# Transformer layer with causal attention and a top-2 mixture-of-experts feed-forward

A Trainium2 kernel in raw Bass, and a series of changes to it. Each change is traced through the code, then its result is given.

The kernel builds one list, `SCHED`, of parts, and every engine walks that list in order and runs the branches that concern it. PE makes scores, value products, projections and expert products in PSUM, using two pairs `sc`, three rotating auxiliary banks `aux` and the accumulator `ov`; Act and the Vector engine evacuate them, and Pool or the Vector engine masks the diagonal blocks. Token rows are scattered by indirect DMA from `xrow` into expert slots in `xs`, which clear parts first fill with zeros and spare destinations; expert results go back to `ys` by sends on six lanes. Semaphores order the engines and transfers against each other, and the tables `AUXI`, `PAIRI`, `D_AFTER`, `A_AFTER`, `SELS` and `CLEARS` derive the awaited counts from positions in `SCHED`.

## The inputs

The reference program's inputs, by name, type and shape:

~~~text
L0_attn_x: float32 [4, 1024, 128]
L0_attn_w_qkv: float32 [128, 384]
L0_attn_w_proj: float32 [128, 128]
L0_attn_b_proj: float32 [128]
L0_ffn_Wg: float32 [8, 128]
L0_ffn_W1: float32 [8, 128, 512]
L0_ffn_b1: float32 [8, 512]
L0_ffn_W2: float32 [8, 512, 128]
L0_ffn_b2: float32 [8, 128]
~~~

## The kernel

This version passes the check below. Parts that the changes do not touch are left out, as marked.

~~~python
from contextlib import ExitStack
import concourse.bass as bass
import numpy as np
from concourse import mybir
F32 = mybir.dt.float32
F32R = mybir.dt.float32r
BF16 = mybir.dt.bfloat16
I32 = mybir.dt.int32
ACT = mybir.ActivationFunctionType
ALU = mybir.AluOpType
AX = mybir.AxisListType
B, T, C = 4, 1024, 128
TOK = B * T
P = 128
NT = TOK // P
TPB = T // P
H, D = 16, 8
HG = 4
G4 = H // HG
UNITS = B * G4
E, I = 8, 512
CH = I // P
W = 512
EPS = 1e-5
SCALE = float(D) ** -0.5
LOW = -3.0e38
MASKED = -1.0e30
BK = 256
TOPK = 2
NBLK = (TOPK * TOK - E) // BK + E
GB = 4
FILL = 384
SLOTS = NBLK * BK
XW = C + 1
SPARE = 6
BACK = TOPK * TOK + SPARE * P
THR = TOK // BK
VD = D + 1
VPAD = 32
K_ID, K_MASK, K_U, K_ONE = 0, P, P + W, 2 * P + W
K_RANK = 3 * P + W
K_THR = K_RANK + E
K_LOWER = K_THR + THR
K_BLK = K_LOWER + E * E
K_DEST = K_BLK + NBLK
CONSTS = K_DEST + TOPK * NT + SPARE
SUB = []
# ... lines 48 to 53 left out
NS = len(SUB)
COLS = [sum(x[2] for x in pieces) for c, pieces in SUB]
DIAG = [s for s, (c, pieces) in enumerate(SUB) if pieces[0][1] == P * pieces[0][0]]
SECOND = 3
MAXES = [[(0, 0, P, 0), (2, 0, 3 * P, 0)], [(3, 0, W, 0)], [(1, 0, 2 * P, 0), (5, W, 2 * P, 0)]] + \
        [[(i, 0, W, 1)] for i in range(4, TPB)] + [[(4, W, P, 0), (6, W, 3 * P, 0)], [(7, W, W, 0)]]
NM = HG * len(MAXES)
HALF_M = HG * 3
EARLY_M = 18
FFN_UNIT = list(range(3, UNITS - 1))
GROUP_OF = {u: f for f, u in enumerate(FFN_UNIT)}
NGRP = len(FFN_UNIT)
FIRST = [NBLK * f // NGRP for f in range(NGRP + 1)]
VG_TILES = [[TPB * b + t for t in x] for b in range(B) for x in ((0, 1, 2), (3, 4, 5), (6, 7))]
NORM_TILES = [range(0, 4), range(4, 8)] + [range(TPB * b, TPB * b + TPB) for b in range(1, B)]
PIECES = 13
CLEAR_FROM, CLEAR_UNTIL = (1, 0), (3, SECOND)
SCATTER_FROM, SCATTER_STEPS = 9, 20
VECTOR_NORMS = 3
BESIDE_M = 3
ROUTE = 12
def scatters_in(n, s):
    return CLEAR_FROM <= (n, s) < CLEAR_UNTIL
def blocks_of(f):
    return range(FIRST[f], FIRST[f + 1])
def uses(f, i):
    return sum(FIRST[g + 1] - FIRST[g] > i for g in range(f + 1))
def user_before(f, i):
    for g in range(f - 1, -1, -1):
        if FIRST[g + 1] - FIRST[g] > i:
            return g, FIRST[g] + i
    return None
def sent(lane, f):
    return len(range(lane, BK // P * FIRST[f], SPARE))
def half_of(f, i):
    return [b for b in blocks_of(f) if (b - FIRST[f]) // 2 == i]
def maxima():
    return [("max", n, m) for n in range(UNITS) for m in range(NM)]
def with_negations(group):
    return list(group) + [("negate", x[1], int(x[2] == NM - 1)) for x in group if x[2] in (HALF_M - 1, NM - 1)]
def setup_parts():
    parts = [("stats", 0), ("stats", 1), ("weights",), ("norm", 0), ("norm", 1), ("warm", -1, -3, 11)]
    parts += [("xt", 0), ("warm", -1, -2, 3), ("xt", 1)]
    parts += [("qk", 0, j, c) for c in range(2) for j in range(2)]
    parts += [("relay", 0)] + [("fetch", e) for e in range(E)] + [("relay", 1)]
    parts += [("vg", 0), ("stats", 2), ("vg", 1), ("vg", 2), ("stats", 3), ("norm", 2), ("norm", 3)]
    parts.append(("warm", -1, 0, 6))
    early = maxima()[:EARLY_M]
    for i, x in enumerate(early):
        parts.extend(AHEAD.get(i, []))
        parts.extend(with_negations([x]))
        if i + 1 == HALF_M + 1:
            parts.append(("rows", 0, 0))
    parts.extend(AHEAD[EARLY_M])
    return parts
AHEAD = {0: [("xt", 2)], 2: [("xt", 3)], 4: [("stats", 4), ("norm", 4), ("vg", 3)], 6: [("vg", 4)], 7: [("vg", 5)],
         8: [("xt", 4)], 10: [("xt", 5)], 12: [("vg", 6)], 13: [("vg", 7)], 14: [("vg", 8)], 16: [("xt", 6)],
         EARLY_M: [("xt", 7), ("vg", 9), ("vg", 10), ("vg", 11)]}
BESIDE = {
    (0, 0): [("relay", 2), ("w1", 0), ("clear", 0), ("clear", 1)],
    (0, 1): [("route", 0), ("route", 1), ("w1", 1), ("clear", 2), ("clear", 3)],
    (0, 2): [("route", 2), ("route", 3), ("w1", 2), ("w1_out", 0), ("clear", 4), ("clear", 5)],
    (0, 3): [("route", 4), ("gate",), ("prefix",), ("w1", 3), ("w1_out", 1), ("clear", 6), ("clear", 7)],
    (0, 4): [("route", 5), ("route", 6), ("w1_out", 2), ("clear", 8), ("clear", 9)],
    (0, 5): [("route", 7), ("route", 8), ("w1_out", 3), ("clear", 10), ("clear", 11)],
    (0, 6): [("route", 9), ("route", 10), ("w1", 4), ("clear", 12)],
    (0, 7): [("route", 11), ("w1", 5), ("w1_out", 4)],
    (0, 8): [("w1", 6), ("w1_out", 5)],
    (0, 9): [("w1", 7), ("w1_out", 6)],
    (1, 0): [("w1_out", 7), ("bias_out",)],
}
def row_phase(n, s, maxima):
    low, high = [x for x in maxima if x[2] % HG < 2], [x for x in maxima if x[2] % HG >= 2]
    first = [(low, 1), (high, 0)] if len(low) >= len(high) else [(high, 0), (low, 1)]
    parts = []
    for beside, half in first:
        parts += beside[:1] + [("scores", n, s, half)] + beside[1:]
    return parts
def counts(n):
    if n in GROUP_OF and GROUP_OF[n] > 0:
        rest = NM - BESIDE_M * len(blocks_of(GROUP_OF[n]))
        return [rest * (i + 1) // NS - rest * i // NS for i in range(NS)]
    first = [9, 9] if n == 0 else [5, 4]
    rest = 0 if n == UNITS - 1 else 27 - (BESIDE_M * len(blocks_of(0)) if n == FFN_UNIT[0] else 0)
    return first + [rest * (i + 1) // 8 - rest * i // 8 for i in range(8)]
def unit_parts(n, stream):
    parts, f, nf = [], GROUP_OF.get(n), GROUP_OF.get(n + 1)
    late_rows = []
    def take(count):
        group = with_negations([next(stream) for _ in range(count)])
        late_rows.extend(("rows",) + x[1:] for x in group if x[0] == "negate")
        return group
    def late_values():
        if n > 0:
            parts.extend([("values", n - 1, NS - 1), ("evacuate", n - 1, 1)])
# ... lines 149 to 153 left out
            if b - FIRST[f] == 1:
                late_values()
            parts.extend(take(BESIDE_M))
        if f + 1 < NGRP:
            parts.append(("load_up", f + 1))
    subs = [(b, u) for b in blocks_of(f) for u in range(BK // P)] if f is not None else []
    step_of = [6, 6, 7, 7, 8, 8] if f == 0 else list(range(2, 8)) if len(subs) == 6 else list(range(1, 9))
    for s in range(NS):
        due, late_rows[:] = list(late_rows), []
        group = take(counts(n)[s])
        parts.append(("step", n, s))
        only = [x for x in group if x[0] == "max"]
        parts.extend(row_phase(n, s, only[:4]))
# ... lines 167 to 189 left out
        if s == 7 and n % G4 == G4 - 1:
            parts.append(("columns", n // G4, 0))
        if s == NS - 1 and n == UNITS - 1:
            parts.append(("project", B - 1, 0))
        if (n, s) in ((2, 3), (2, 7)):
            parts.append(("load_up", 0) if s == 3 else ("load_down", 0))
        if f == 0 and s == 2:
            parts.append(("load_rows", 0))
        if f == 0 and s in (3, 5, 7, 8):
            parts.append(("reload", (3, 5, 7, 8).index(s)))
        if f == 0 and s in (4, 5):
            parts.append(("rows_in", 0, s - 4))
        if f == 0 and s == 5:
            for b in blocks_of(0):
                parts.append(("hidden", 0, b))
                parts.extend(take(BESIDE_M))
            parts.append(("load_up", 1))
        if s == (9 if f == 0 else 8) and f is not None and f + 1 < NGRP:
            parts.append(("load_down", f + 1))
        if nf and s == 6:
            parts.append(("load_rows", nf))
        step = NS * n + s - SCATTER_FROM
        if 0 <= step < SCATTER_STEPS:
            parts.extend([("scatter", 0, 0)] * (TOPK * NT * (step + 1) // SCATTER_STEPS - TOPK * NT * step // SCATTER_STEPS))
        if n == UNITS - 1 and s in (0, 2):
            parts.extend(("fetch_back", b) for b in range(B) if (b > 0) == (s > 0))
        if n == UNITS - 1 and s in (2, 4, 6, 8):
            b = (2, 4, 6, 8).index(s)
            parts.append(("combine", b))
            if b < B - 1:
# ... lines 220 to 222 left out
def aim(n, s):
    if (n, s) == (0, 0):
        return 0
    return 2900 if n in GROUP_OF else 3300 if n == UNITS - 1 else 4000
def array_use(part):
    what = part[0]
    if what == "scores":
        return COLS[part[2]] // 2
    if what == "values":
        return 4 * COLS[part[2]]
    if what == "max":
        return W // 4
    return {"turn": 1024, "xt": 1024, "columns": 1024, "rows_in": 1024, "project": 2048, "down": 2048, "rows": 256,
            "qk": 3 * W, "vg": 9 * (C + E), "hidden": 12 * BK}.get(what, 0)
def fill(parts):
    out = []
    for i, x in enumerate(parts):
        if x[0] != "step":
            out.append(x)
            continue
        end = next((j for j in range(i + 1, len(parts)) if parts[j][0] == "step" or parts[j][0] == "hidden"), len(parts))
        n, s = x[1:]
        short = aim(n, s) - sum(array_use(y) for y in parts[i:end])
        if short > 0:
            out.append(("warm", n, s, -(-short // FILL)))
    return out
def schedule():
    parts, stream = setup_parts(), iter(maxima()[EARLY_M:])
    for n in range(UNITS):
        parts += unit_parts(n, stream)
    n = UNITS - 1
    parts += [("store", B - 1, 0), ("values", n, NS - 1), ("warm", n, NS, 4), ("evacuate", n, 1), ("turn", n, 1),
              ("warm", n, NS + 1, 4), ("columns", B - 1, 1), ("warm", n, NS + 2, 3), ("project", B - 1, 1),
              ("store", B - 1, 1)]
    parts = fill(parts)
    scatters = iter([(t, k) for k in range(TOPK) for t in range(NT)])
    return [("scatter",) + next(scatters) if x[0] == "scatter" else x for x in parts]
SCHED = schedule()
FREES = {"xt": "D", "qk": "D", "vg": "A", "max": "D", "prefix": "D", "rows": "A", "turn": "D", "columns": "A",
         "project": "D", "rows_in": "D", "down": "D"}
AUX = [x for x in SCHED if x[0] in FREES]
AUXI = {x: i for i, x in enumerate(AUX)}
NEXT_AUX = {x: next((y for y in SCHED[i:] if y[0] in FREES), None) for i, x in enumerate(SCHED) if x[0] == "warm"}
D_AFTER = {x: sum(FREES[y[0]] == "D" for y in AUX[:i + 1]) for i, x in enumerate(AUX)}
A_AFTER = {x: sum(FREES[y[0]] == "A" for y in AUX[:i + 1]) for i, x in enumerate(AUX)}
PAIRS = [x for x in SCHED if x[0] in ("scores", "hidden")]
PAIRI = {x: i for i, x in enumerate(PAIRS)}
HIGH = {x: i for i, x in enumerate(x for x in SCHED if x[0] in ("xt", "qk", "rows_in"))}
NORMS = {x: i for i, x in enumerate(x for x in SCHED if x[0] == "norm")}
STATS = {x: i for i, x in enumerate(x for x in SCHED if x[0] == "stats")}
XT = {x: i for i, x in enumerate(x for x in SCHED if x[0] == "xt")}
VALS = {x: i for i, x in enumerate(x for x in SCHED if x[0] == "values")}
EVAC = {x: i for i, x in enumerate(x for x in SCHED if x[0] == "evacuate")}
SELS = {x: i for i, x in enumerate(x for x in SCHED if x[0] == "scores" and x[2] in DIAG and not scatters_in(*x[1:3]))}
CLEARS = {x: i for i, x in enumerate(x for x in SCHED if x[0] == "scores" and x[2] in DIAG and scatters_in(*x[1:3]))}
TURNS = {x: i for i, x in enumerate(x for x in SCHED if x[0] == "turn")}
PROJ = {x: i for i, x in enumerate(x for x in SCHED if x[0] == "project")}
ROWS = {x: i for i, x in enumerate(x for x in SCHED if x[0] == "rows")}
RELAYS = [x for x in SCHED if x[0] == "relay"]
LAST_MAX = {(n, c): max(D_AFTER["max", n, m] for m in (range(HALF_M) if c == 0 else range(HALF_M, NM)))
            for n in range(UNITS) for c in range(2)}
PACED = {x: [y for y in SCHED[:i] if y[0] == "scores"][-1] for i, x in enumerate(SCHED)
         if x[0] == "scatter" and any(y[0] == "scores" for y in SCHED[:i])}
def both(table, n, s):
    return max(table["scores", n, s, half] for half in range(2)) + 1
def norm_of(r):
    return next(i for i, tiles in enumerate(NORM_TILES) if 4 * r in tiles)
def relays(n):
    return 16 * (6 + 7 * (n // 3))
def wait(eng, sem, value):
    if value > 0:
        eng.wait_ge(sem, value)
def bcast(ap, n):
    return ap.unsqueeze(len(ap.shape)).to_broadcast([*ap.shape, n])
def mid(ap, n):
    return ap.unsqueeze(1).to_broadcast([ap.shape[0], n, ap.shape[1]])
def layer_kernel(nc, x, w_qkv, w_proj, b_proj, Wg, W1, b1, W2, b2, consts, out):
    ctx = ExitStack()
    with ctx:
        def sb(name, shape, dt=F32):
            return ctx.enter_context(nc.sbuf_tensor(name, shape, dt))
        def sem(name):
            return ctx.enter_context(nc.semaphore(name))
# ... lines 306 to 352 left out
        def gtile(i):
            return tmp[:, i * NT * E:(i + 1) * NT * E].rearrange("p (t e) -> p t e", e=E)
# ... lines 355 to 367 left out
        sc = [ctx.enter_context(nc.psum_tensor(f"sc{i}", [P, 2, W], F32)) for i in range(2)]
        aux = [ctx.enter_context(nc.psum_tensor(f"aux{i}", [P, W], F32)) for i in range(3)]
        ov = ctx.enter_context(nc.psum_tensor("ov", [P, W], F32))
        w1_scr = nc.dram_tensor("w1_scr", [E, P, 2 * I], F32, kind="Internal").ap()
        b1_scr = nc.dram_tensor("b1_scr", [P, E, CH], F32, kind="Internal").ap()
        b2_scr = nc.dram_tensor("b2_scr", [E, C], F32, kind="Internal").ap()
        xs = nc.dram_tensor("xs", [SLOTS, XW], F32, kind="Internal").ap()
        ys = nc.dram_tensor("ys", [BACK, C], F32, kind="Internal").ap()
# ... lines 376 to 382 left out
        pchain, mv_ready, rstd_ready = sem("pchain"), sem("mv_ready"), sem("rstd_ready")
        xn_ready = [sem(f"xn_ready{i}") for i in range(len(NORM_TILES))]
        wall_ready, wh_done, wl_done = sem("wall_ready"), sem("wh_done"), sem("wl_done")
        w1h_done, w1l_done, w1_stored = sem("w1h_done"), sem("w1l_done"), sem("w1_stored")
        zeroed, zrow_zero, v_ones = sem("zeroed"), sem("zrow_zero"), sem("v_ones")
        cnt_ready, dlt_ready, ex_ready, slots_ready = sem("cnt_ready"), sem("dlt_ready"), sem("ex_ready"), sem("slots_ready")
        scattered, reloaded, gathered = sem("scattered"), [sem(f"reloaded{b}") for b in range(B)], [sem(f"gathered{b}") for b in range(B)]
        relayed = [sem(f"relayed{i}") for i in range(3)]
        aux_ready, aux_d, aux_a, high_done = sem("aux_ready"), sem("aux_d"), sem("aux_a"), sem("high_done")
        sc_ready, sc_done, sel_done, pv_done, ot_evac = sem("sc_ready"), sem("sc_done"), sem("sel_done"), sem("pv_done"), sem("ot_evac")
        mrow_done, negh_done, mneg_ready = sem("mrow_done"), sem("negh_done"), sem("mneg_ready")
        rows_set = [sem(f"rows_set{i}") for i in range(2)]
        rden_done, cleared = sem("rden_done"), sem("cleared")
# ... lines 396 to 399 left out
        block = ctx.enter_context(nc.Block())
        def bank(part):
            return aux[AUXI[part] % 3]
        def pair(part):
            return sc[PAIRI[part] % 2]
        @block.sync
        def _(sp):
# ... lines 407 to 417 left out
            for part in SCHED:
                what = part[0]
                if what == "relay":
# ... lines 421 to 424 left out
                    else:
                        sp.wait_ge(sc_ready, both(PAIRI, n - 3, NS - 1))
                    if n % G4 == 0:
                        sp.wait_ge(aux_d, D_AFTER["qk", n // G4, 1, 1])
# ... lines 429 to 443 left out
                    e = part[1]
                    sp.dma_start(w1_in[:, e, :], W1[e]).then_inc(w1_loaded, 16)
                elif what == "clear":
                    i = part[1]
                    sp.wait_ge(zrow_zero, 1)
                    sp.wait_ge(dest_set, 2)
                    sp.dma_start(xs.rearrange("(g v p) c -> g p v c", p=P, v=SPARE)[i], zrow).then_inc(xs_zero, 16)
                elif what == "rows":
                    n, c = part[1:]
                    sp.wait_ge(aux_a, A_AFTER[part])
                    sp.dma_start(qT[n % 3][3:P:4, W * c:W * c + W].bitcast(F32), mT[:, :].bitcast(F32)) \
                        .then_inc(rows_set[c], 16)
                elif what == "w1_out":
                    e = part[1]
                    sp.wait_ge(w1l_done, e + 1)
                    sp.dma_start(w1_scr[e], w1b[e % GB][:, :, :].bitcast(F32).rearrange("p a i -> p (a i)")) \
                        .then_inc(w1_stored, 16)
                elif what == "reload":
                    b = part[1]
                    if b == 0:
                        sp.wait_ge(scattered, 16 * TOPK * NT)
                    sp.dma_start(res[:, TPB * b:TPB * b + TPB, :], x_v[:, b]).then_inc(reloaded[b], 16)
                elif what == "load_rows":
                    f = part[1]
                    if f == 0:
                        sp.wait_ge(scattered, 16 * TOPK * NT)
                    else:
                        sp.wait_ge(aux_ready, AUXI["rows_in", f - 1, 1] + 1)
                        sp.wait_ge(back_ready, f)
                    sp.dma_start(xsin[:, 0:2 * len(blocks_of(f)), :],
                                 xs[BK * FIRST[f]:BK * FIRST[f + 1]].rearrange("(t p) c -> p t c", p=P)) \
                        .then_inc(rows_loaded, 16)
                elif what == "load_up":
# ... lines 477 to 480 left out
                    for i, b in enumerate(blocks_of(f)):
                        if user_before(f, i):
                            sp.wait_ge(sc_ready, PAIRI[("hidden",) + user_before(f, i)] + 1)
                        experts[b] = sp.value_load(eb[0:1, b:b + 1], min_val=0, max_val=E - 1)
                        sp.dma_start(w1b[i][:, :, :].bitcast(F32).rearrange("p a i -> p (a i)"),
# ... lines 486 to 501 left out
                elif what == "fetch_back":
                    b = part[1]
                    for lane in range(SPARE):
                        sp.wait_ge(returned[lane], 16 * sent(lane, NGRP))
                    sp.wait_ge(aux_ready, AUXI["qk", B - 1, 1, 1] + 1)
                    rows = ys[TOPK * T * b:TOPK * T * (b + 1)].rearrange("(t p k) c -> k p t c", p=P, k=TOPK)
                    for k in range(TOPK):
                        sp.dma_start(yg[k][:, TPB * b:TPB * b + TPB, :], rows[k]).then_inc(gathered[b], 16)
                elif what == "store":
                    b, c = part[1:]
# ... lines 512 to 520 left out
        def _(pool):
# ... lines 522 to 529 left out
            for part in SCHED:
                what = part[0]
                if what == "stats":
                    i = part[1]
                    t = slice(NORM_TILES[i][0], NORM_TILES[i][-1] + 1)
                    pool.wait_ge(mv_ready, i + 1)
                    nc.gpsimd.tensor_scalar(veps[:, t], meanvar[:, t, 1], EPS, None, ALU.add).then_inc(pchain, 1)
                    chains += 1
                    pool.wait_ge(pchain, chains)
                    nc.gpsimd.tensor_tensor(rstd[:, t], veps[:, t], half_[:, 0:len(NORM_TILES[i])], ALU.pow) \
                        .then_inc(rstd_ready, 1)
                elif what == "norm" and part[1] >= VECTOR_NORMS:
                    i = part[1]
                    pool.wait_ge(rstd_ready, i + 1)
                    for t in NORM_TILES[i]:
                        last_ = nc.gpsimd.tensor_scalar(xn[:, t, :], xn[:, t, :], meanvar[:, t, 0:1], rstd[:, t:t + 1],
# ... lines 546 to 548 left out
                elif what == "weights":
                    pool.wait_ge(wh_done, 1)
                    nc.gpsimd.tensor_tensor(wl[:, :], wall[:, :], wh[:, :].bitcast(F32), ALU.subtract).then_inc(wl_done, 1)
                    pool.wait_ge(b_loaded, 32)
                    nc.gpsimd.tensor_tensor(b2s, b2s, bps, ALU.add).then_inc(b_summed, 1)
                    nc.gpsimd.memset(zrow[:, :, 0:C], 0.0).then_inc(zrow_zero, 1)
                    pool.wait_ge(c_loaded, 16)
                    nc.gpsimd.tensor_copy(zrow[:, :, C], spare).then_inc(dest_set, 1)
                    nc.gpsimd.tensor_copy(xrow[:, :, C], dest[0]).then_inc(dest_set, 1)
                elif what == "w1":
                    e = part[1]
                    pool.wait_ge(w1h_done, e + 1)
                    nc.gpsimd.tensor_tensor(w1b[e % GB][:, 1, :], w1_in[:, e, :], w1b[e % GB][:, 0, :].bitcast(F32),
                                            ALU.subtract).then_inc(w1l_done, 1)
                elif what == "scatter":
                    t, k = part[1:]
                    if part in PACED:
                        pool.wait_ge(sc_done, PAIRI[PACED[part]] + 1)
                    if (t, k) == (0, 0):
                        pool.wait_ge(slots_ready, 1)
                        for i, tiles in enumerate(NORM_TILES):
                            pool.wait_ge(xn_ready[i], len(tiles) // 4)
                        pool.wait_ge(xs_zero, 16 * PIECES)
                    if (t, k) == (0, 1):
                        pool.wait_ge(scattered, 16 * NT)
                        nc.gpsimd.tensor_copy(xrow[:, :, C], dest[1]).then_inc(dest_set, 1)
                        pool.wait_ge(dest_set, 3)
                    nc.gpsimd.indirect_dma_start(
                        out=xs[:, :], out_offset=bass.IndirectOffsetOnAxis(ap=posi[:, k, t:t + 1], axis=0),
                        in_=xrow[:, t, :], in_offset=None).then_inc(scattered, 16)
                elif part in SELS:
                    s, half = part[2:]
                    pool.wait_ge(sc_done, PAIRI[part] + 1)
                    for _, _, _, at in SUB[s][1]:
                        block_ = probs[:, s % 2, 2 * half:2 * half + 2, at:at + P]
                        last_ = nc.gpsimd.affine_select(out=block_, in_=block_, compare_op=ALU.is_ge, fill=0.0, base=0,
                                                        pattern=[[0, 2], [1, P]], channel_multiplier=-1)
                    last_.then_inc(sel_done, 1)
                elif what == "rows_in" and part[2] == 1:
                    f = part[1]
                    subs = BK // P * len(blocks_of(f))
                    pool.wait_ge(rows_loaded, 16 * (f + 1))
                    nc.gpsimd.tensor_copy(back[:, f % 2, 0:subs], xsin[:, 0:subs, C]).then_inc(back_ready, 1)
                elif what == "send":
                    f, b, u = part[1:]
                    i = BK // P * (b - FIRST[f]) + u
                    pool.wait_ge(back_ready, f + 1)
                    pool.wait_ge(aux_d, D_AFTER["down", f, b, u])
                    lane, turn_ = (BK // P * b + u) % SPARE, (BK // P * b + u) // SPARE
                    wait(pool, returned[lane], 16 * turn_)
                    nc.gpsimd.indirect_dma_start(
                        out=ys[:, :], out_offset=bass.IndirectOffsetOnAxis(ap=back[:, f % 2, i:i + 1], axis=0),
                        in_=ysb[:, i, :], in_offset=None).then_inc(returned[lane], 16)
        @block.scalar
        def _(act):
# ... lines 604 to 608 left out
            one = kT[0][:, 0:1].bitcast(F32)
            nc.scalar.copy(v[:, :], one.to_broadcast([P, NT * H * VD + VPAD])).then_inc(v_ones, 1)
            for part in SCHED:
                what = part[0]
# ... lines 613 to 618 left out
                elif what == "weights":
                    act.wait_ge(wall_ready, 1)
                    nc.scalar.copy(wh[:, :], wall[:, :]).then_inc(wh_done, 1)
                elif what == "xt":
                    r = part[1]
                    act.wait_ge(aux_ready, AUXI[part] + 1)
                    nc.scalar.copy(xh[:, W * r:W * r + W], bank(part)[:, :]).then_inc(high_done, 1)
                elif what == "qk":
                    b, j, c = part[1:]
                    act.wait_ge(aux_ready, AUXI[part] + 1)
                    if b > 0:
                        act.wait_ge(relayed[(G4 * b - 1) % 3], relays(G4 * b - 1))
                    nc.scalar.copy(kqh[:, j, W * c:W * c + W], bank(part)[:, :]).then_inc(high_done, 1)
                elif what == "vg":
                    tiles = VG_TILES[part[1]]
# ... lines 634 to 639 left out
                    nc.scalar.copy(dst[:, :, :, 0:D], src[:, :, 0:C].rearrange("p t (h d) -> p t h d", d=D))
                    nc.scalar.copy(logits[:, t0:t0 + m, :], src[:, :, C:C + E]).then_inc(aux_a, 1)
                elif what == "w1":
                    e = part[1]
# ... lines 644 to 651 left out
                elif what == "rows":
                    act.wait_ge(aux_ready, AUXI[part] + 1)
                    i = ROWS[part]
                    for c in range(2):
                        before = sum(1 for x, k in ROWS.items() if k < i and x[2] == c)
                        wait(act, rows_set[c], 16 * before)
                    nc.scalar.copy(mT[:, :].bitcast(F32R), bank(part)[:, 0:P]).then_inc(aux_a, 1)
                elif what == "scores":
                    n, s, half = part[1:]
# ... lines 661 to 702 left out
        def _(pe):
            def aux_free(part):
                i = AUXI[part] - 3
                if i >= 0:
                    if FREES[AUX[i][0]] == "D":
                        pe.wait_ge(aux_d, D_AFTER[AUX[i]])
                    else:
                        pe.wait_ge(aux_a, A_AFTER[AUX[i]])
            def split_product(out_, wh_, wl_, mh, ml):
                nc.tensor.matmul(out_, wh_, mh, start=True, stop=False)
                nc.tensor.matmul(out_, wh_, ml, start=False, stop=False)
                return nc.tensor.matmul(out_, wl_, mh, start=False, stop=True)
            def split_tokens(dst, tok):
                nc.tensor.matmul(dst, xh[:, tok], wh[:, 2 * C:3 * C + E], start=True, stop=False)
                nc.tensor.matmul(dst, xh[:, tok], wl[:, 2 * C:3 * C + E], start=False, stop=False)
                return nc.tensor.matmul(dst, xl[:, tok], wh[:, 2 * C:3 * C + E], start=False, stop=True)
            pe.wait_ge(c_loaded, 16)
            pe.wait_ge(s_loaded, 32)
            nc.tensor.transpose(ov[:, 0:P], small, ident).then_inc(smallT_ready, 1)
            for part in SCHED:
                what = part[0]
# ... lines 724 to 731 left out
                elif what == "qk":
                    b, j, c = part[1:]
                    if b == 0:
                        pe.wait_ge(wl_done, 1)
                    pe.wait_ge(aux_d, D_AFTER["xt", 2 * b + c])
                    tok = slice(T * b + W * c, T * b + W * c + W)
                    split_product(bank(part)[:, :], wh[:, C * j:C * j + C], wl[:, C * j:C * j + C],
                                  xh[:, tok], xl[:, tok]).then_inc(aux_ready, 1)
                elif what == "vg":
                    for i, t in enumerate(VG_TILES[part[1]]):
                        tok = slice(P * t, P * t + P)
                        dst = bank(part)[:, (C + E) * i:(C + E) * (i + 1)]
                        if i == 0:
                            pe.wait_ge(aux_d, D_AFTER["xt", VG_TILES[part[1]][-1] // 4])
                        last_ = split_tokens(dst, tok)
                    last_.then_inc(aux_ready, 1)
# ... lines 748 to 762 left out
                elif what == "prefix":
                    pe.wait_ge(cnt_ready, 1)
                    nc.tensor.matmul(bank(part)[:, 0:E], causal, cnt8, start=True, stop=True)
                    nc.tensor.matmul(bank(part)[:, E:2 * E], ones, cnt8, start=True, stop=True).then_inc(aux_ready, 1)
                elif what == "scores":
                    n, s, half = part[1:]
                    wait(pe, sc_done, PAIRI[part] - 1)
                    if s in (0, SECOND):
                        pe.wait_ge(rows_set[s // SECOND], 16 * (n + 1))
                    for j, q, cols, at in SUB[s][1]:
                        for h in (2 * half, 2 * half + 1):
# ... lines 774 to 776 left out
                    last_.then_inc(sc_ready, 1)
                elif what == "values":
                    n, s = part[1:]
                    c, pieces = SUB[s]
                    if pieces[0][0] == 0 and ("evacuate", n - 1 + c, 1 - c) in EVAC:
                        pe.wait_ge(ot_evac, EVAC["evacuate", n - 1 + c, 1 - c] + 1)
                    if s in DIAG and scatters_in(n, s):
                        pe.wait_ge(cleared, both(CLEARS, n, s))
                    elif s in DIAG:
                        pe.wait_ge(sel_done, both(SELS, n, s))
                    else:
                        pe.wait_ge(sc_done, both(PAIRI, n, s))
                    for j, q, cols, at in pieces:
                        for h in range(HG):
                            vat = H * VD * (TPB * (n // G4) + j) + VD * (HG * (n % G4) + h)
                            last_ = nc.tensor.matmul(ov[32 * h:32 * h + 32, W - cols:W], v[:, vat:vat + 32],
                                                     probs[:, s % 2, h, at:at + cols], start=(j == 0),
                                                     stop=(s in (SECOND - 1, NS - 1)))
                    last_.then_inc(pv_done, 1)
                elif what == "warm":
                    unit = NEXT_AUX[part]
                    if unit:
                        aux_free(unit)
                        src = kT[0] if part[2] < 0 else wh
                        if part[2] == -3:
                            pe.wait_ge(zeroed, 1)
                        for _ in range(part[3]):
                            nc.tensor.matmul(bank(unit)[:, 0:FILL], src[:, 0:P], src[:, 0:FILL], start=True, stop=True)
                elif what == "turn":
                    n, c = part[1:]
                    pe.wait_ge(ot_evac, EVAC["evacuate", n, c] + 1)
                    for t in range(4):
                        last_ = nc.tensor.transpose(bank(part)[:, P * t:P * t + P], ot[:, c, P * t:P * t + P], ident)
                    last_.then_inc(aux_ready, 1)
# ... lines 811 to 833 left out
                elif what == "hidden":
                    f, b = part[1:]
                    wait(pe, sc_done, PAIRI[part] - 1)
                    i = b - FIRST[f]
                    pe.wait_ge(up_loaded[i], 16 * uses(f, i))
                    pe.wait_ge(aux_d, D_AFTER["rows_in", f, i // 2])
                    cols = slice(BK * i, BK * i + BK)
                    for ch in range(CH):
# ... lines 842 to 845 left out
                elif what == "down":
                    f, b, u = part[1:]
                    pe.wait_ge(sc_done, PAIRI["hidden", f, b] + 1)
                    i = b - FIRST[f]
                    pe.wait_ge(down_loaded[i], 48 * uses(f, i))
# ... lines 851 to 855 left out
        def _(dve):
            links = [0]
            def link(ins):
                links[0] += 1
                ins.then_inc(chain, 1)
                dve.wait_ge(chain, links[0])
            def best(top, rank, values_):
                link(nc.vector.reduce_max(top, values_, axis=AX.X))
                link(nc.vector.tensor_tensor(eq, values_, bcast(top, E), ALU.is_equal))
                link(nc.vector.tensor_tensor(eq, eq, mid(rank8, NT), ALU.mult))
                link(nc.vector.reduce_max(rank, eq, axis=AX.X))
            def route(step):
                pre, tot = cnts[:, 0:E], cnts[:, E:2 * E]
                if step == 0:
                    dve.wait_ge(aux_a, A_AFTER["vg", len(VG_TILES) - 1])
                    nc.vector.memset(scan[0], 0.0)
                    link(nc.vector.memset(scan[1], 0.0))
# ... lines 873 to 916 left out
            def low_part(part, dst, high, cols):
                dve.wait_ge(high_done, HIGH[part] + 1)
                nc.vector.tensor_tensor(dst, bank(part)[:, 0:cols], high.bitcast(F32), ALU.subtract).then_inc(aux_d, 1)
# ... lines 920 to 933 left out
            for part in SCHED:
# ... lines 935 to 983 left out
                elif part in CLEARS:
                    s, half = part[2:]
                    dve.wait_ge(sc_done, PAIRI[part] + 1)
                    for _, _, _, at in SUB[s][1]:
                        block_ = probs[:, s % 2, 2 * half:2 * half + 2, at:at + P]
# ... lines 989 to 995 left out
                elif what == "prefix":
                    dve.wait_ge(aux_ready, AUXI[part] + 1)
                    nc.vector.tensor_copy(cnts, bank(part)[:, 0:2 * E]).then_inc(aux_d, 1)
                elif what == "turn":
                    n, c = part[1:]
                    src = bank(part)[:, :].rearrange("p (t h r) -> p t h r", h=HG, r=32)
                    dve.wait_ge(aux_ready, AUXI[part] + 1)
                    nc.vector.reciprocal(rden[:, :, :], src[:, :, :, D]).then_inc(rden_done, 1)
                    dve.wait_ge(rden_done, TURNS[part] + 1)
                    nc.vector.tensor_tensor(attn[:, 4 * c:4 * c + 4, n % G4], src[:, :, :, 0:D], bcast(rden[:, :, :], D),
                                            ALU.mult).then_inc(aux_d, 1)
                elif what == "project":
                    b, c = part[1:]
                    dve.wait_ge(aux_ready, AUXI[part] + 1)
                    dve.wait_ge(reloaded[b], 16)
                    if b == B - 1:
                        dve.wait_ge(comb2_done, B)
# ... lines 1013 to 1019 left out
                elif what == "down":
# ... lines 1021 to 1023 left out
                    if i == 0 and u == 0:
                        for lane in range(SPARE):
                            wait(dve, returned[lane], 16 * sent(lane, f))
                    nc.vector.tensor_tensor(ysb[:, BK // P * i + u, :], bank(part)[:, 0:C], bias[i][:, CH:CH + C],
                                            ALU.add).then_inc(aux_d, 1)
                elif what == "combine":
                    b = part[1]
                    dve.wait_ge(gathered[b], 16 * TOPK)
                    if b < B - 1:
                        dve.wait_ge(aux_d, D_AFTER["project", b, 1])
                    else:
                        dve.wait_ge(reloaded[b], 16)
                    for k in range(TOPK):
                        if k == 1:
# ... lines 1038 to 1043 left out
_INS = ["L0_attn_x", "L0_attn_w_qkv", "L0_attn_w_proj", "L0_attn_b_proj", "L0_ffn_Wg", "L0_ffn_W1", "L0_ffn_b1",
        "L0_ffn_W2", "L0_ffn_b2"]
def shape_constants():
# ... lines 1047 to 1051 left out
    c[:, K_RANK:K_RANK + E] = np.arange(E, 0, -1)
    c[:, K_THR:K_THR + THR] = BK * np.arange(THR)
    c[:, K_LOWER:K_LOWER + E * E] = np.tril(np.ones((E, E)), -1).reshape(-1)
    c[:, K_BLK:K_BLK + NBLK] = np.arange(NBLK)
    for k in range(TOPK):
        c[:, K_DEST + NT * k:K_DEST + NT * k + NT] = TOPK * (P * np.arange(NT)[None, :] + np.arange(P)[:, None]) + k
    c[:, K_DEST + TOPK * NT:] = TOPK * TOK + P * np.arange(SPARE)[None, :] + np.arange(P)[:, None]
    return c
def kernel(**inputs):
    import concourse.bacc as bacc
    from concourse.bass_utils import run_bass_kernel_spmd
    nc = bacc.Bacc("TRN2", target_bir_lowering=False, num_devices=1)
    arrays, args = {}, []
    for name in _INS:
        a = np.ascontiguousarray(inputs[name])
        arrays[f"in_{name}"] = a
        args.append(nc.dram_tensor(f"in_{name}", a.shape, mybir.dt.from_np(a.dtype), kind="ExternalInput").ap())
    arrays["shape_consts"] = shape_constants()
    args.append(nc.dram_tensor("shape_consts", (P, CONSTS), F32, kind="ExternalInput").ap())
    args.append(nc.dram_tensor("out_0", (B, T, C), F32, kind="ExternalOutput").ap())
    layer_kernel(nc, *args)
    r = run_bass_kernel_spmd(nc, [arrays], core_ids=[0])
    return r.results[0]["out_0"]
~~~

## The check

Each version is built for the chip and then run in the instruction-level simulator with its race detector on. The run must end, and the outputs must be finite and agree with the reference within bounds. A version can fail by a data race (a PSUM bank conflict among them), a semaphore race, a deadlock, NaN or inf, wrong values, a read of memory that it has not written, or a refusal by the build. The simulator fills memory that was never written with NaN and refuses most reads of bytes that still belong to an earlier tile.

## Change 1, to the kernel above

~~~diff
--- before.py
+++ after.py
@@ -67,13 +67,11 @@
 VG_TILES = [[TPB * b + t for t in x] for b in range(B) for x in ((0, 1, 2), (3, 4, 5), (6, 7))]
 NORM_TILES = [range(0, 4), range(4, 8)] + [range(TPB * b, TPB * b + TPB) for b in range(1, B)]
 PIECES = 13
-CLEAR_FROM, CLEAR_UNTIL = (1, 0), (3, SECOND)
-SCATTER_FROM, SCATTER_STEPS = 9, 20
+SCATTERS = (1, 2)
+SCATTER_FROM, SCATTER_STEPS = 8, 24
 VECTOR_NORMS = 3
 BESIDE_M = 3
 ROUTE = 12
-def scatters_in(n, s):
-    return CLEAR_FROM <= (n, s) < CLEAR_UNTIL
 def blocks_of(f):
     return range(FIRST[f], FIRST[f + 1])
 def uses(f, i):
@@ -208,9 +206,8 @@
             parts.append(("load_down", f + 1))
         if nf and s == 6:
             parts.append(("load_rows", nf))
-        step = NS * n + s - SCATTER_FROM
-        if 0 <= step < SCATTER_STEPS:
-            parts.extend([("scatter", 0, 0)] * (TOPK * NT * (step + 1) // SCATTER_STEPS - TOPK * NT * step // SCATTER_STEPS))
+        if (n, s) == (SCATTERS[0] - 1, NS - 1):
+            parts.extend(("scatter", t, k) for k in range(TOPK) for t in range(NT))
         if n == UNITS - 1 and s in (0, 2):
             parts.extend(("fetch_back", b) for b in range(B) if (b > 0) == (s > 0))
         if n == UNITS - 1 and s in (2, 4, 6, 8):
@@ -273,8 +270,8 @@
 XT = {x: i for i, x in enumerate(x for x in SCHED if x[0] == "xt")}
 VALS = {x: i for i, x in enumerate(x for x in SCHED if x[0] == "values")}
 EVAC = {x: i for i, x in enumerate(x for x in SCHED if x[0] == "evacuate")}
-SELS = {x: i for i, x in enumerate(x for x in SCHED if x[0] == "scores" and x[2] in DIAG and not scatters_in(*x[1:3]))}
-CLEARS = {x: i for i, x in enumerate(x for x in SCHED if x[0] == "scores" and x[2] in DIAG and scatters_in(*x[1:3]))}
+SELS = {x: i for i, x in enumerate(x for x in SCHED if x[0] == "scores" and x[2] in DIAG and x[1] not in SCATTERS)}
+CLEARS = {x: i for i, x in enumerate(x for x in SCHED if x[0] == "scores" and x[2] in DIAG and x[1] in SCATTERS)}
 TURNS = {x: i for i, x in enumerate(x for x in SCHED if x[0] == "turn")}
 PROJ = {x: i for i, x in enumerate(x for x in SCHED if x[0] == "project")}
 ROWS = {x: i for i, x in enumerate(x for x in SCHED if x[0] == "rows")}
@@ -780,7 +777,7 @@
                     c, pieces = SUB[s]
                     if pieces[0][0] == 0 and ("evacuate", n - 1 + c, 1 - c) in EVAC:
                         pe.wait_ge(ot_evac, EVAC["evacuate", n - 1 + c, 1 - c] + 1)
-                    if s in DIAG and scatters_in(n, s):
+                    if s in DIAG and n in SCATTERS:
                         pe.wait_ge(cleared, both(CLEARS, n, s))
                     elif s in DIAG:
                         pe.wait_ge(sel_done, both(SELS, n, s))
~~~

The change puts all scatter parts at the end of the unit before `SCATTERS` and assigns every diagonal block of units 1 and 2 to `CLEARS`. Two things are to be checked: whether the Pool's run of scatters, paced by one `sc_done` count, waits on nothing that depends on later Pool work, and whether each diagonal part is masked exactly once under the semaphore its `values` part awaits.

All 64 scatters stand at the end of step (0, 9), so `PACED` maps each to the last `scores` part of that step, pair index 19, and the Pool waits for `sc_done` at 20. Those 20 pairs all belong to unit 0. The selects that unit 0's `values` parts await are the Pool's work at these same `scores` parts, ahead of the first scatter. The clears counted by `xs_zero`, the normalisation and the routing have their parts in setup and in unit 0 up to step (0, 7). The wait on `scattered` for 16 * 32 equals the 32 scatters already issued. Nothing behind the run is needed.

`SELS` takes diagonal parts with `x[1] not in SCATTERS`, and `CLEARS` those with `x[1] in SCATTERS`. The tests are complements, so each diagonal part has one owner: the Vector engine in units 1 and 2, Pool elsewhere. `values` branches on the same `n in SCATTERS` and takes its count, the larger index of the two halves plus one, from the matching table. Units 1 and 2 therefore need no mask from the Pool while it scatters.

Verdict: it passes the check.

Result: the version passed the check.

## Change 2, to the kernel above

~~~diff
--- before.py
+++ after.py
@@ -69,6 +69,7 @@
 PIECES = 13
 CLEAR_FROM, CLEAR_UNTIL = (1, 0), (3, SECOND)
 SCATTER_FROM, SCATTER_STEPS = 9, 20
+BURST = 5
 VECTOR_NORMS = 3
 BESIDE_M = 3
 ROUTE = 12
@@ -157,7 +158,7 @@
         if f + 1 < NGRP:
             parts.append(("load_up", f + 1))
     subs = [(b, u) for b in blocks_of(f) for u in range(BK // P)] if f is not None else []
-    step_of = [6, 6, 7, 7, 8, 8] if f == 0 else list(range(2, 8)) if len(subs) == 6 else list(range(1, 9))
+    step_of = [7, 7, 7, 8, 8, 8] if f == 0 else list(range(2, 8)) if len(subs) == 6 else list(range(1, 9))
     for s in range(NS):
         due, late_rows[:] = list(late_rows), []
         group = take(counts(n)[s])
@@ -193,13 +194,13 @@
             parts.append(("project", B - 1, 0))
         if (n, s) in ((2, 3), (2, 7)):
             parts.append(("load_up", 0) if s == 3 else ("load_down", 0))
-        if f == 0 and s == 2:
+        if f == 0 and s == 3:
             parts.append(("load_rows", 0))
         if f == 0 and s in (3, 5, 7, 8):
             parts.append(("reload", (3, 5, 7, 8).index(s)))
-        if f == 0 and s in (4, 5):
-            parts.append(("rows_in", 0, s - 4))
-        if f == 0 and s == 5:
+        if f == 0 and s in (5, 6):
+            parts.append(("rows_in", 0, s - 5))
+        if f == 0 and s == 6:
             for b in blocks_of(0):
                 parts.append(("hidden", 0, b))
                 parts.extend(take(BESIDE_M))
@@ -447,7 +448,7 @@
                     i = part[1]
                     sp.wait_ge(zrow_zero, 1)
                     sp.wait_ge(dest_set, 2)
-                    sp.dma_start(xs.rearrange("(g v p) c -> g p v c", p=P, v=SPARE)[i], zrow).then_inc(xs_zero, 16)
+                    sp.dma_start(xs.rearrange("(g p v) c -> g p v c", p=P, v=SPARE)[i], zrow).then_inc(xs_zero, 16)
                 elif what == "rows":
                     n, c = part[1:]
                     sp.wait_ge(aux_a, A_AFTER[part])
@@ -562,8 +563,6 @@
                                             ALU.subtract).then_inc(w1l_done, 1)
                 elif what == "scatter":
                     t, k = part[1:]
-                    if part in PACED:
-                        pool.wait_ge(sc_done, PAIRI[PACED[part]] + 1)
                     if (t, k) == (0, 0):
                         pool.wait_ge(slots_ready, 1)
                         for i, tiles in enumerate(NORM_TILES):
@@ -573,6 +572,8 @@
                         pool.wait_ge(scattered, 16 * NT)
                         nc.gpsimd.tensor_copy(xrow[:, :, C], dest[1]).then_inc(dest_set, 1)
                         pool.wait_ge(dest_set, 3)
+                    if (NT * k + t) % BURST == 0 and NT * k + t > 0:
+                        pool.wait_ge(scattered, 16 * (NT * k + t))
                     nc.gpsimd.indirect_dma_start(
                         out=xs[:, :], out_offset=bass.IndirectOffsetOnAxis(ap=posi[:, k, t:t + 1], axis=0),
                         in_=xrow[:, t, :], in_offset=None).then_inc(scattered, 16)
~~~

The change paces scatters by `scattered` every `BURST` transfers, lays `zrow` over `xs` as `(g p v)`, and moves group 0's expert parts a step later. Two things are to be checked: whether sends in flight on different lanes of `returned` never share a spare row of `ys`, and whether each `BURST` wait on `scattered` counts every scatter issued so far and no other.

Under `(g p v)`, row `6 * p + v` of a 768-row piece receives the spare number 8192 + 128 * v + p. Over 128 values of p and 6 of v this is one-to-one. A send covers 128 consecutive slots, and its lane `(BK // P * b + u) % SPARE` names one sixth of a piece. Different lanes hold different rows of the piece, hence different spare rows of `ys`. Two sends on one lane do repeat spare rows, and `wait(pool, returned[lane], 16 * turn_)` awaits every earlier send of that lane.

`schedule` hands scatters out with `k` outside and `t` inside, so before scatter `NT * k + t` exactly that many have been issued, each adding 16 to `scattered`. The waits at 5, 10, up to 60 ask for all of it. The Trainium skill's page on DMA says a shared semaphore misleads when a later transfer fills the count; here none later has been issued.

Group 0 keeps its order: `rows_in` at steps 5 and 6, `hidden` at 6, `step_of` 7 and 8, with `load_rows` 1 appended after the second `rows_in`.

Verdict: it passes the check.

Result: the version passed the check.

## Change 3, on top of change 2

~~~diff
--- before.py
+++ after.py
@@ -69,7 +69,7 @@
 PIECES = 13
 CLEAR_FROM, CLEAR_UNTIL = (1, 0), (3, SECOND)
 SCATTER_FROM, SCATTER_STEPS = 9, 20
-BURST = 5
+UNDER_WAY = 2
 VECTOR_NORMS = 3
 BESIDE_M = 3
 ROUTE = 12
@@ -387,7 +387,7 @@
         w1h_done, w1l_done, w1_stored = sem("w1h_done"), sem("w1l_done"), sem("w1_stored")
         zeroed, zrow_zero, v_ones = sem("zeroed"), sem("zrow_zero"), sem("v_ones")
         cnt_ready, dlt_ready, ex_ready, slots_ready = sem("cnt_ready"), sem("dlt_ready"), sem("ex_ready"), sem("slots_ready")
-        scattered, reloaded, gathered = sem("scattered"), [sem(f"reloaded{b}") for b in range(B)], [sem(f"gathered{b}") for b in range(B)]
+        scattered, reloaded, gathered = [sem(f"scattered{i}") for i in range(UNDER_WAY)], [sem(f"reloaded{b}") for b in range(B)], [sem(f"gathered{b}") for b in range(B)]
         relayed = [sem(f"relayed{i}") for i in range(3)]
         aux_ready, aux_d, aux_a, high_done = sem("aux_ready"), sem("aux_d"), sem("aux_a"), sem("high_done")
         sc_ready, sc_done, sel_done, pv_done, ot_evac = sem("sc_ready"), sem("sc_done"), sem("sel_done"), sem("pv_done"), sem("ot_evac")
@@ -448,7 +448,7 @@
                     i = part[1]
                     sp.wait_ge(zrow_zero, 1)
                     sp.wait_ge(dest_set, 2)
-                    sp.dma_start(xs.rearrange("(g p v) c -> g p v c", p=P, v=SPARE)[i], zrow).then_inc(xs_zero, 16)
+                    sp.dma_start(xs.rearrange("(g v p) c -> g p v c", p=P, v=SPARE)[i], zrow).then_inc(xs_zero, 16)
                 elif what == "rows":
                     n, c = part[1:]
                     sp.wait_ge(aux_a, A_AFTER[part])
@@ -462,12 +462,14 @@
                 elif what == "reload":
                     b = part[1]
                     if b == 0:
-                        sp.wait_ge(scattered, 16 * TOPK * NT)
+                        for lane in range(UNDER_WAY):
+                            sp.wait_ge(scattered[lane], 16 * TOPK * NT // UNDER_WAY)
                     sp.dma_start(res[:, TPB * b:TPB * b + TPB, :], x_v[:, b]).then_inc(reloaded[b], 16)
                 elif what == "load_rows":
                     f = part[1]
                     if f == 0:
-                        sp.wait_ge(scattered, 16 * TOPK * NT)
+                        for lane in range(UNDER_WAY):
+                            sp.wait_ge(scattered[lane], 16 * TOPK * NT // UNDER_WAY)
                     else:
                         sp.wait_ge(aux_ready, AUXI["rows_in", f - 1, 1] + 1)
                         sp.wait_ge(back_ready, f)
@@ -563,20 +565,24 @@
                                             ALU.subtract).then_inc(w1l_done, 1)
                 elif what == "scatter":
                     t, k = part[1:]
+                    if part in PACED:
+                        pool.wait_ge(sc_done, PAIRI[PACED[part]] + 1)
                     if (t, k) == (0, 0):
                         pool.wait_ge(slots_ready, 1)
                         for i, tiles in enumerate(NORM_TILES):
                             pool.wait_ge(xn_ready[i], len(tiles) // 4)
                         pool.wait_ge(xs_zero, 16 * PIECES)
                     if (t, k) == (0, 1):
-                        pool.wait_ge(scattered, 16 * NT)
+                        for lane in range(UNDER_WAY):
+                            pool.wait_ge(scattered[lane], 16 * NT // UNDER_WAY)
                         nc.gpsimd.tensor_copy(xrow[:, :, C], dest[1]).then_inc(dest_set, 1)
                         pool.wait_ge(dest_set, 3)
-                    if (NT * k + t) % BURST == 0 and NT * k + t > 0:
-                        pool.wait_ge(scattered, 16 * (NT * k + t))
+                    i = NT * k + t
+                    if i >= UNDER_WAY:
+                        pool.wait_ge(scattered[i % UNDER_WAY], 16 * (i // UNDER_WAY))
                     nc.gpsimd.indirect_dma_start(
                         out=xs[:, :], out_offset=bass.IndirectOffsetOnAxis(ap=posi[:, k, t:t + 1], axis=0),
-                        in_=xrow[:, t, :], in_offset=None).then_inc(scattered, 16)
+                        in_=xrow[:, t, :], in_offset=None).then_inc(scattered[i % UNDER_WAY], 16)
                 elif part in SELS:
                     s, half = part[2:]
                     pool.wait_ge(sc_done, PAIRI[part] + 1)
@@ -796,13 +802,16 @@
                     last_.then_inc(pv_done, 1)
                 elif what == "warm":
                     unit = NEXT_AUX[part]
-                    if unit:
-                        aux_free(unit)
+                    if part[1] < 0:
                         src = kT[0] if part[2] < 0 else wh
                         if part[2] == -3:
                             pe.wait_ge(zeroed, 1)
                         for _ in range(part[3]):
-                            nc.tensor.matmul(bank(unit)[:, 0:FILL], src[:, 0:P], src[:, 0:FILL], start=True, stop=True)
+                            nc.tensor.matmul(sc[1][:, 1, 0:FILL], src[:, 0:P], src[:, 0:FILL], start=True, stop=True)
+                    elif unit:
+                        aux_free(unit)
+                        for _ in range(part[3]):
+                            nc.tensor.matmul(bank(unit)[:, 0:FILL], wh[:, 0:P], wh[:, 0:FILL], start=True, stop=True)
                 elif what == "turn":
                     n, c = part[1:]
                     pe.wait_ge(ot_evac, EVAC["evacuate", n, c] + 1)
@@ -1056,7 +1065,7 @@
     c[:, K_BLK:K_BLK + NBLK] = np.arange(NBLK)
     for k in range(TOPK):
         c[:, K_DEST + NT * k:K_DEST + NT * k + NT] = TOPK * (P * np.arange(NT)[None, :] + np.arange(P)[:, None]) + k
-    c[:, K_DEST + TOPK * NT:] = TOPK * TOK + P * np.arange(SPARE)[None, :] + np.arange(P)[:, None]
+    c[:, K_DEST + TOPK * NT:] = TOPK * TOK + np.arange(SPARE)[None, :] + SPARE * np.arange(P)[:, None]
     return c
 def kernel(**inputs):
     import concourse.bacc as bacc
~~~

The change splits `scattered` into two alternating semaphores, restores the `PACED` waits, renumbers the spare destinations together with the layout of `zrow`, and moves setup warm matmuls to `sc[1]`. Two things are to be checked: whether every wait on a `scattered` lane equals the increments issued on that lane, and whether no other instruction needs `sc[1]` while the setup warm matmuls write it.

Scatter `i = NT * k + t` uses lane `i % 2`, and before it that lane has received scatters `i % 2`, `i % 2 + 2`, up to `i - 2`, which is `i // 2` of them. `pool.wait_ge(scattered[i % UNDER_WAY], 16 * (i // UNDER_WAY))` asks for exactly their sum, so one scatter per lane is in flight. At `(0, 1)`, 16 scatters per lane give 256, the value of `16 * NT // UNDER_WAY`. At the end 32 per lane give 512, which `reload` and `load_rows` await on both lanes.

The setup warm parts issue 11, 3 and 6 matmuls into `sc[1][:, 1, 0:FILL]`, inside one bank. `pair(part)` hands `sc[1]` to odd entries of `PAIRS`, which holds only `scores` and `hidden`; `setup_parts` lists neither. PE meets the first odd pair in unit 0, after all 20 matmuls, and the Trainium skill's PSUM page states that matmul writes land in issue order. `sc_ready` is raised by the later scores matmul, so its reader sees scores.

The spare numbers 8192 + v + 6 * p, with lane v, stay distinct.

Verdict: it passes the check.

Result: the version passed the check.

## Change 4, on top of change 3

~~~diff
--- before.py
+++ after.py
@@ -802,16 +802,13 @@
                     last_.then_inc(pv_done, 1)
                 elif what == "warm":
                     unit = NEXT_AUX[part]
-                    if part[1] < 0:
+                    if unit:
+                        aux_free(unit)
                         src = kT[0] if part[2] < 0 else wh
                         if part[2] == -3:
                             pe.wait_ge(zeroed, 1)
                         for _ in range(part[3]):
-                            nc.tensor.matmul(sc[1][:, 1, 0:FILL], src[:, 0:P], src[:, 0:FILL], start=True, stop=True)
-                    elif unit:
-                        aux_free(unit)
-                        for _ in range(part[3]):
-                            nc.tensor.matmul(bank(unit)[:, 0:FILL], wh[:, 0:P], wh[:, 0:FILL], start=True, stop=True)
+                            nc.tensor.matmul(bank(unit)[:, 0:FILL], src[:, 0:P], src[:, 0:FILL], start=True, stop=True)
                 elif what == "turn":
                     n, c = part[1:]
                     pe.wait_ge(ot_evac, EVAC["evacuate", n, c] + 1)
@@ -1065,7 +1062,7 @@
     c[:, K_BLK:K_BLK + NBLK] = np.arange(NBLK)
     for k in range(TOPK):
         c[:, K_DEST + NT * k:K_DEST + NT * k + NT] = TOPK * (P * np.arange(NT)[None, :] + np.arange(P)[:, None]) + k
-    c[:, K_DEST + TOPK * NT:] = TOPK * TOK + np.arange(SPARE)[None, :] + SPARE * np.arange(P)[:, None]
+    c[:, K_DEST + TOPK * NT:] = TOPK * TOK + P * np.arange(SPARE)[None, :] + np.arange(P)[:, None]
     return c
 def kernel(**inputs):
     import concourse.bacc as bacc
~~~

The change returns the setup warm matmuls to the bank of the next auxiliary part and numbers the spare destinations by `P * v + p` again. Two things are to be checked: whether the spare destinations stay disjoint between lanes of `returned` under the `(g v p)` layout of `zrow`, and whether `aux_free` holds each warm matmul until the last reader of its bank has finished.

`zrow` is laid over `xs` as `(g v p)`, so slot `128 * v + p` of a piece carries the spare number 8192 + 128 * v + p. A send takes 128 consecutive slots, and its lane, `(BK // P * b + u) % SPARE`, equals v. Lane v owns rows 8192 + 128 * v to 8192 + 128 * v + 127 of `ys`, six ranges that do not touch. Repeats on one lane in later pieces are held by `wait(pool, returned[lane], 16 * turn_)`.

A warm part writes `bank(unit)` of the next auxiliary part, after `aux_free(unit)`. That call waits for `AUX[AUXI[part] - 3]`, the previous holder of the same of three banks. For the first warm parts the units are `xt` 0 and 1, indices 0 and 1, and nothing held the banks before. For the third the unit is `xt` 2, index 9, so it waits on `aux_a` for `vg` 0, index 6, whose final Act copy raises it. For an `xt` or `qk` holder Act reads first, and `low_part` waits for `high_done` before it reads and raises `aux_d`, so that count covers both readers. PE then runs the real part after its warm matmuls.

Verdict: it passes the check.

Result: the version passed the check.

## Change 5, on top of change 1

~~~diff
--- before.py
+++ after.py
@@ -206,8 +206,9 @@
             parts.append(("load_down", f + 1))
         if nf and s == 6:
             parts.append(("load_rows", nf))
-        if (n, s) == (SCATTERS[0] - 1, NS - 1):
-            parts.extend(("scatter", t, k) for k in range(TOPK) for t in range(NT))
+        step = NS * n + s - SCATTER_FROM
+        if 0 <= step < SCATTER_STEPS:
+            parts.extend([("scatter", 0, 0)] * (TOPK * NT * (step + 1) // SCATTER_STEPS - TOPK * NT * step // SCATTER_STEPS))
         if n == UNITS - 1 and s in (0, 2):
             parts.extend(("fetch_back", b) for b in range(B) if (b > 0) == (s > 0))
         if n == UNITS - 1 and s in (2, 4, 6, 8):
~~~

The change spreads the scatters over 24 steps from step 8, while `CLEARS` still covers units 1 and 2 alone. Two things are to be checked: whether the Pool's scatters in units 0 and 3 can complete their waits without needing a later `affine_select` on the same queue, and whether all 64 scatters are scheduled after `route` 11 and before `load_rows` of group 0.

`SCATTER_FROM` 8 and `SCATTER_STEPS` 24 cover steps 8 to 31, that is (0, 8) to (3, 1). In units 0 and 3 a scatter stands after the `scores` of its own step, and `PACED` names the last of those. The `values` parts that PE passes to finish that pair are of that step or earlier ones, and the selects these await are Pool work at `scores` parts already behind it on the queue. In units 1 and 2 the masks come from the Vector engine through `cleared`. The `scattered` wait at `(0, 1)` falls at (2, 0), when the first 32 scatters, all of `k` 0, have been issued by (1, 9). The waits need nothing further along the Pool's list.

`route` 11 stands in `BESIDE` at (0, 7). The first step issues 64 // 24 = 2 scatters, at (0, 8). The quotients telescope to 64 * 24 // 24 = 64 at (3, 1), and `schedule` numbers them through both values of `k`. `load_rows` 0 follows at (3, 2) and `reload` 0 at (3, 3); each waits for 16 * 64, exactly what was issued.

Verdict: it passes the check.

Result: the version passed the check.

## Change 6, on top of change 2

~~~diff
--- before.py
+++ after.py
@@ -448,7 +448,7 @@
                     i = part[1]
                     sp.wait_ge(zrow_zero, 1)
                     sp.wait_ge(dest_set, 2)
-                    sp.dma_start(xs.rearrange("(g p v) c -> g p v c", p=P, v=SPARE)[i], zrow).then_inc(xs_zero, 16)
+                    sp.dma_start(xs.rearrange("(g v p) c -> g p v c", p=P, v=SPARE)[i], zrow).then_inc(xs_zero, 16)
                 elif what == "rows":
                     n, c = part[1:]
                     sp.wait_ge(aux_a, A_AFTER[part])
@@ -563,6 +563,8 @@
                                             ALU.subtract).then_inc(w1l_done, 1)
                 elif what == "scatter":
                     t, k = part[1:]
+                    if part in PACED:
+                        pool.wait_ge(sc_done, PAIRI[PACED[part]] + 1)
                     if (t, k) == (0, 0):
                         pool.wait_ge(slots_ready, 1)
                         for i, tiles in enumerate(NORM_TILES):
@@ -796,13 +798,16 @@
                     last_.then_inc(pv_done, 1)
                 elif what == "warm":
                     unit = NEXT_AUX[part]
-                    if unit:
-                        aux_free(unit)
+                    if part[1] < 0:
                         src = kT[0] if part[2] < 0 else wh
                         if part[2] == -3:
                             pe.wait_ge(zeroed, 1)
                         for _ in range(part[3]):
-                            nc.tensor.matmul(bank(unit)[:, 0:FILL], src[:, 0:P], src[:, 0:FILL], start=True, stop=True)
+                            nc.tensor.matmul(sc[1][:, 1, 0:FILL], src[:, 0:P], src[:, 0:FILL], start=True, stop=True)
+                    elif unit:
+                        aux_free(unit)
+                        for _ in range(part[3]):
+                            nc.tensor.matmul(bank(unit)[:, 0:FILL], wh[:, 0:P], wh[:, 0:FILL], start=True, stop=True)
                 elif what == "turn":
                     n, c = part[1:]
                     pe.wait_ge(ot_evac, EVAC["evacuate", n, c] + 1)
@@ -1056,7 +1061,7 @@
     c[:, K_BLK:K_BLK + NBLK] = np.arange(NBLK)
     for k in range(TOPK):
         c[:, K_DEST + NT * k:K_DEST + NT * k + NT] = TOPK * (P * np.arange(NT)[None, :] + np.arange(P)[:, None]) + k
-    c[:, K_DEST + TOPK * NT:] = TOPK * TOK + P * np.arange(SPARE)[None, :] + np.arange(P)[:, None]
+    c[:, K_DEST + TOPK * NT:] = TOPK * TOK + np.arange(SPARE)[None, :] + SPARE * np.arange(P)[:, None]
     return c
 def kernel(**inputs):
     import concourse.bacc as bacc
~~~

The change lays `zrow` over `xs` as `(g v p)`, renumbers the spare destinations, restores the `PACED` waits beside the `BURST` waits, and moves setup warm matmuls to `sc[1]`. Two things are to be checked: whether `sc[1]` has no other user until those matmuls are done, and whether sends in flight on different lanes of `returned` have disjoint spare rows in `ys`.

The warm parts with `part[1] < 0` are the three in `setup_parts`, 11, 3 and 6 matmuls into `sc[1][:, 1, 0:FILL]`. `sc` tensors are given out by `pair(part)` as `sc[PAIRI[part] % 2]`, and `PAIRS` holds `scores` and `hidden` parts, of which setup lists none. The first odd pair is in unit 0, behind all 20 matmuls in PE's list. Matmuls complete in program order, so the scores written there land last, and the reader is released by `sc_ready`, raised by that scores matmul. The source `wh` of the third warm part was already needed by PE's `qk` parts, behind `wl_done`.

With `(g v p)`, slot `128 * v + p` of a piece gets the spare number 8192 + v + 6 * p. A send's lane equals v, and all numbers on lane v have remainder v modulo 6 above 8192, so lanes share none. One lane repeats its rows in later pieces, behind `wait(pool, returned[lane], 16 * turn_)`.

The restored `PACED` wait names scores ahead of its scatter, and each `BURST` wait still equals all increments issued.

Verdict: it passes the check.

Result: the version passed the check.

## Change 7, on top of change 5

~~~diff
--- before.py
+++ after.py
@@ -94,11 +94,14 @@
     parts += [("xt", 0), ("warm", -1, -2, 3), ("xt", 1)]
     parts += [("qk", 0, j, c) for c in range(2) for j in range(2)]
     parts += [("relay", 0)] + [("fetch", e) for e in range(E)] + [("relay", 1)]
+    parts += [("clear", i) for i in range(6)]
     parts += [("vg", 0), ("stats", 2), ("vg", 1), ("vg", 2), ("stats", 3), ("norm", 2), ("norm", 3)]
-    parts.append(("warm", -1, 0, 6))
+    parts.append(("warm", -1, 0, 28))
     early = maxima()[:EARLY_M]
     for i, x in enumerate(early):
         parts.extend(AHEAD.get(i, []))
+        if i > 0:
+            parts.append(("warm", -1, i, 2))
         parts.extend(with_negations([x]))
         if i + 1 == HALF_M + 1:
             parts.append(("rows", 0, 0))
~~~

The change adds `clear` 0 to 5 and further warm matmuls to `setup_parts`. Two things are to be checked: whether each added warm matmul writes a bank that `aux_free` has shown to be released, and whether the count `16 * PIECES` on `xs_zero` is reached only when every clearing write to `xs` in the schedule has landed, before the first scatter.

The 17 added parts `("warm", -1, i, 2)` each stand directly before a `max` part, so `NEXT_AUX` is that part. `aux_free(unit)` waits for the holder three places back in `AUX`, the last user of the bank, and PE runs the `max` after the warm matmuls. This place holds.

`setup_parts` now lists clears 0 to 5, while `BESIDE` still lists 0 to 12: 19 clears for 13 pieces. Clear 0 runs in setup and again at (0, 0), onto the same 768 rows of `xs`. Its branch waits only for `zrow_zero` and `dest_set`, both long reached, and never for `xs_zero`. The Trainium skill's DMA page states that a shared queue does not order two transfers' writes, so the second write to `xs` races with the first.

Both copy the same `zrow`, so this overlap alone leaves the same bytes on a chip. The second fault could do harm: 19 clears raise 304 against a wait of 16 * 13 = 208, so a clear can land on scattered rows. The race at (0, 0) is met first, since scatters start at (0, 8).

Verdict: it fails with a data race.

Result: the version failed with a data race.

~~~text
RaceCondition: Single-core race (core 0)
WRITE(xs) without proper synchronization with prior op WRITE(xs) that updates xs_zero to 16, but this WRITE only waited on xs_zero >= 0. Both are SDMA packets (numbered per (queue, engine) ring, over the whole run, in the order their producers registered them): prior is packets on HWDGE queue of SP (qSPDynamicHW) engines 0,1,2,3,4,5,6,7,8,9,10,11,12,13,14,15 (#28 on engine 0); current is packets on HWDGE queue of SP (qSPDynamicHW) engines 0,1,2,3,4,5,6,7,8,9,10,11,12,13,14,15 (#41 on engine 0): same ring (engine 0), but no packet from #28 up to (not including) #41 carries DMB or WB, and a bit  [cut]
[cut]
~~~
